# A change to a kernel

A Trainium2 kernel in raw Bass. Each change is traced through the code before it is run; then its result is given, and at the end why.

## The inputs

From the reference program:

~~~python
kernel_name = 'mk_hybrid_d1_jaxref_r8_d2a28d'
~~~

The reference program's inputs, by name, type and shape:

~~~text
L0_attn_a_x: float32 [32, 256, 128]
L0_attn_a_W_qkv: float32 [384, 128]
L0_attn_a_b_qkv: float32 [384]
L0_attn_a_W_out: float32 [128, 128]
L0_attn_a_b_out: float32 [128]
L0_attn_b_Wq: float32 [128, 128]
L0_attn_b_Wk: float32 [128, 128]
L0_attn_b_Wv: float32 [128, 128]
L0_attn_b_Wp: float32 [128, 128]
L0_attn_b_pos_emb_k: float32 [256, 8]
L0_ffn_gate_w: float32 [32, 128]
L0_ffn_gate_bias: float32 [32]
L0_ffn_w_gate: float32 [32, 64, 128]
L0_ffn_w_up: float32 [32, 64, 128]
L0_ffn_w_down: float32 [32, 128, 64]
L0_ffn_sh_gate: float32 [128, 128]
L0_ffn_sh_up: float32 [128, 128]
L0_ffn_sh_down: float32 [128, 128]
~~~

## The kernel

This version passes the check below. Parts that the changes do not touch are left out, as marked.

~~~python
import concourse.bass as bass
from concourse import mybir
from contextlib import ExitStack
BATCH, T, D = 32, 256, 128
P = 128
HALVES = T // P
H = 16
HD = D // H
TOPK = int(T * 0.3)
NE, NI = 32, 64
EB = NE * NI // P
NBLK = EB + 1
# ... lines 13 to 16 left out
CH = H // 4
# ... lines 18 to 20 left out
VW = HD + 1
EPS = 1e-5
SCALE_A = float(D) ** -0.5
SCALE_B = float(HD) ** -0.5
# ... lines 25 to 44 left out
def build(nc, x, W_qkv, b_qkv, W_out, b_out, Wq, Wk, Wv, Wp, pos, gate_w, gate_bias,
# ... lines 46 to 52 left out
    with ctx:
        def sb(name, shape, dt=f32):
            return ctx.enter_context(nc.sbuf_tensor(name, shape, dt))
        def sem(name):
            return ctx.enter_context(nc.semaphore(name))
        bank = [ctx.enter_context(nc.psum_tensor(f"bank{i}", [P, 512], f32)) for i in range(8)]
# ... lines 59 to 73 stand in the diff
        wkT = sb("wkT", [P, D])
        wvbT = sb("wvbT", [P, D])
        wpT = sb("wpT", [P, D])
        px = sb("px", [P, T + (A - 1) * J])
        mask_h16 = sb("mask_h16", [P, H])
# ... lines 79 to 90 left out
        xn = sb("xn", [P, HALVES, D])
        xT = sb("xT", [P, T])
# ... lines 93 to 97 left out
        rinv = sb("rinv", [P, HALVES * H])
        onrm = sb("onrm", [P, HALVES, D])
        oT = sb("oT", [P, T])
# ... lines 101 to 112 left out
        gnat = sb_setup("gnat", [NE, D])
        pnat = sb_setup("pnat", [P, 2, HD])
        pext = sb_setup("pext", [HD, 2 * T + J])
        s_ones = sem("s_ones")
        s_const = sem("s_const")
        s_w = sem("s_w")
# ... lines 119 to 125 left out
        b_egd = b_qkv.rearrange("(w r e g d) -> w e g d r", w=3, r=2, e=2, g=4)
# ... lines 127 to 129 left out
        with nc.Block() as block:
            @block.sync
            def _(sp):
                sp.wait_ge(s_setv, 1)
                for i, w in enumerate((W_qkv[0:P, :], W_qkv[P:2 * P, :], W_qkv[2 * P:3 * P, :], W_out,
                                       Wq, Wk, Wv, Wp, sh_gate, sh_up, sh_down)):
# ... lines 136 to 143 stand in the diff
                        row = PAD32 * g + PAD16 * e
                        sp.dma_start(bqs[row:row + HD, :, e], b_egd[0, e, g], allow_slow_non_contiguous=True).then_inc(s_w, 16)
                sp.dma_start(stage[:, 0], w_gate.rearrange("e i h -> (e i) h").rearrange("(k p) h -> p k h", p=P)).then_inc(s_w, 16)
                sp.dma_start(stage[:, 1], w_up.rearrange("e i h -> (e i) h").rearrange("(k p) h -> p k h", p=P)).then_inc(s_w, 16)
                sp.dma_start(stage[:, 2].rearrange("h k (e i) -> h (k e) i", e=2), w_down.rearrange("e h i -> h e i")).then_inc(s_w, 16)
                for c in range(4):
                    n = BATCH * HALVES // 4
                    sp.dma_start(xres[:, c * n:(c + 1) * n, :], x_dram[:, c * n:(c + 1) * n, :]).then_inc(s_x, 16)
                sp.wait_ge(s_pext, 1)
                for n in range(2 * J):
                    j = n % J
                    sp.dma_start(px[HD * n:HD * n + HD, :], pext[:, J - 1 - j:J - 1 - j + T + (A - 1) * J]).then_inc(s_px, 16)
# ... lines 156 to 158 left out
            def _(pool):
                one = [
                    pool.memset(ident[:, :], 0.0), pool.memset(mask_h16[:, :], 1.0),
                    pool.memset(half_pow[:, :], -0.5), pool.memset(eps_t[:, :], EPS),
                ]
                one[-1].then_inc(s_ones, 1)
                pool.wait_ge(s_ones, 1)
# ... lines 166 to 173 stand in the diff
            @block.tensor
            def _(pe):
                pe.wait_ge(s_const, 1)
                pe.wait_ge(s_w, 16 * 27)
                jobs = ([nat[:, i, :] for i in range(11)]
# ... lines 179 to 186 left out
                for k in range(2):
                    last = nc.tensor.transpose(bank[4][0:HD, 64 + k * P:64 + (k + 1) * P], pnat[:, k, :], ident[:, :])
                last.then_inc(s_tr, 1)
            @block.vector
            def _(dve):
# ... lines 192 to 198 left out
                def put(n, src):
                    if n < 2:
                        nc.vector.tensor_copy((wqT_a, wkT_a)[n][:, :], src)
                        heads = src.rearrange("p (r e g d) -> p e r g d", r=2, e=2, g=4)
                        for e in range(2):
                            o = (wqsT[:, :, :].rearrange("p (r e) c -> p e r c", e=2)[:, e], wksT[:, :, :])[n]
                            o = o.rearrange("p r (g w) -> p r g w", g=4)[:, :, :, PAD16 * e:PAD16 * e + HD]
                            last = nc.vector.tensor_copy(o, heads[:, e])
                        return last
                    o = {2: wvT[:, :], 3: woT[:, :], 4: wqT[:, :], 5: wkT[:, :], 6: wvbT[:, :], 7: wpT[:, :],
# ... lines 209 to 223 left out
                own.mark(nc.vector.tensor_scalar(pext[:, mid:mid + REL], bank[4][0:HD, 64 + P:64 + 2 * P], 2.0, None, ALU.mult))
# ... lines 225 to 227 left out
                nc.vector.tensor_copy(pext[:, mid + 2 * REL:], pext[:, mid + 2 * REL - 1:mid + 2 * REL].to_broadcast([HD, tail])).then_inc(s_pext, 1)
# ... lines 229 to 233 left out
        def norm_dve(dve, own, b, s):
            rows = xres[:, bass.ds(b * HALVES, HALVES), :]
# ... lines 236 to 245 left out
            n.then_inc(s["xn"], 1)
# ... lines 247 to 255 left out
        GROUPS = BATCH * 2
# ... lines 257 to 262 left out
        def ab(name, shape, dt=f32):
            return actx.enter_context(nc.sbuf_tensor(name, shape, dt))
# ... lines 265 to 268 left out
        vaug4 = ab("vaug4", [P, 2, HALVES, H, PAD32])
# ... lines 270 to 272 left out
        ktok = ab("ktok", [P, HALVES, D])
        qtok = ab("qtok", [P, HALVES, D])
        qnat = ab("qnat", [P, T])
        gram = ab("gram", [P, D])
        prod = ab("prod", [P, HALVES * H, HD])
        sig = ab("sig", [P, 2, H, HALVES])
        var = ab("var", [P, HALVES * H])
        kap = ab("kap", [P, 2, H, HALVES])
        nt0 = ab("nt0", [P, 2, H, HALVES])
# ... lines 282 to 291 left out
        vraw = ab("vraw", [P, HALVES * H, HD])
# ... lines 293 to 295 left out
        pick = ab("pick", [P, 2, GT, 15])
        nxt = ab("nxt", [P, GT])
        mid = ab("mid", [P, NB4, 2, GT])
        fine = ab("fine", [P, NB4, GT])
        fail = ab("fail", [P, GT + 1])
# ... lines 301 to 312 stand in the diff
        PT = bank[3:5]
        O = bank[5]
        o_all = O[:, 0:HALVES * H * VW].rearrange("p (n w) -> p n w", w=VW)
        def runs(t, lag=0, n=GROUPS):
            return not isinstance(t, int) or 0 <= t - lag < n
        def wait(eng, sm, v):
            if not (isinstance(v, int) and v <= 0):
                eng.wait_ge(sm, v)
        M0, M1 = misc
        USES = ({"xT": -1, "q0": -1, "q1": -1, "k": -1, "qn": -1, "qtok": -1, "oT": 2, "mom": -1, "v": -1},
                {"n0": 2, "f0": 1, "ktok": -1, "gram": -1, "n1": 2, "f1": 1, "y": 2})
        def before(m, b, what):
            order = USES[m]
            first = sum(lag == -1 for lag in order.values())
            if not isinstance(b, int):
# ... lines 328 to 335 left out
        def signs(t, what, tiles=GT):
            if not isinstance(t, int):
# ... lines 338 to 344 left out
        def m0_before(b, what):
            return before(0, b, what)
# ... lines 347 to 363 left out
        with nc.Block() as block:
            @block.gpsimd
            def _(pool):
                own = Own(pool, s["pown"])
                pool.memset(half_p[:, :], 0.5)
                pool.memset(ones128[:, :], 1.0)
                pool.memset(mask_bd[:, :, :], 1.0).then_inc(s["ini"], 1)
                pool.wait_ge(s["ini"], 1)
                pool.affine_select(out=mask_bd[:, :, :], in_=mask_bd[:, :, :], compare_op=ALU.is_ge, fill=0.0, base=0,
                                   pattern=[[-HD, H], [0, HD]], channel_multiplier=1).then_inc(s["ini"], 1)
                pool.iota(iota[:, :, :], [[0, GT], [1, 15]], base=1, channel_multiplier=0,
                          allow_small_or_imprecise_dtypes=True)
                pool.wait_ge(s["ini"], 2)
                pool.affine_select(out=mask_bd[:, :, :], in_=mask_bd[:, :, :], compare_op=ALU.is_ge, fill=0.0, base=HD - 1,
                                   pattern=[[HD, H], [0, HD]], channel_multiplier=-1).then_inc(s["ini"], 1)
                def front(b):
                    pool.wait_ge(s["mv"], b + 1)
                    own.link(pool.tensor_tensor(vareps[:, :], mv[:, :, 1], eps_t[:, :], ALU.add))
                    pool.tensor_tensor(rstd[:, :], vareps[:, :], half_pow[:, :], ALU.pow).then_inc(s["rstd"], 1)
                def guess(b, par):
                    pool.wait_ge(s["var"], b + 1)
                    own.link(pool.tensor_tensor(sig[:, par, :, :].rearrange("p h i -> p i h"), var[:, :].rearrange("p (i h) -> p i h", i=HALVES),
                                                half_p[:, :].rearrange("p (i h) -> p i h", i=HALVES), ALU.pow))
# ... lines 387 to 393 stand in the diff
                    par, even = u // 2 % 2, u % 2 == 0
                    bb = t // 2 if isinstance(t, int) else b
                    ahead = not isinstance(bb, int) or 0 <= bb < BATCH - 1
                    def move(k, done, prev, out):
                        wait(pool, s["signs"], signs(t, ("c1", "c2")[k]))
                        kp = kap[:, par, 8 * (u % 2):8 * (u % 2) + 8, :].rearrange("p h i -> p (h i)")
                        pool.sem_inc(s["pgate"], 1)
                        own.link(pool.tensor_scalar(shift[:, :], acc[:, k, u, :], float(T - 2 * TARGET), -0.5 * GAIN[k], ALU.add, ALU.mult))
# ... lines 402 to 407 stand in the diff
                        for h in heads:
                            wait(pool, s["pused"], 8 * (t - lag) + h - 3)
                            pool.sem_inc(s["pgate"], 1)
                            for i in range(HALVES):
# ... lines 412 to 415 left out
                    if runs(t, 1):
                        wait(pool, s["signs"], signs(t - 1, "c3"))
                        wait(pool, s["failed"], t - 2)
                        pool.sem_inc(s["pgate"], 1)
                        own.mark(pool.tensor_scalar(hi_t[:, u % 2, :], nt[:, 1, :], -1.0, None, ALU.mult))
                        own.link(pool.tensor_scalar(kk[:, u % 2, :], acc[:, 2, (u + 3) % 4, :], -0.5, float(TOPK - T // 2), ALU.mult, ALU.add))
                        pool.sem_inc(s["upper"], 1)
                    if even and ahead:
                        front(bb + 1)
# ... lines 425 to 430 stand in the diff
                    if runs(t):
                        move(1, "u2", nt[:, 0, :], nt[:, 1, :])
                    outsiders(2, (2, 3))
                    if not even and ahead:
                        guess(bb + 1, (par + 1) % 2)
                    outsiders(2, (4, 5))
                    if even and runs(bb, 0, BATCH):
# ... lines 438 to 451 stand in the diff
                    if not runs(t):
                        return
                    wait(sp, s["evac"], GT * t + GT)
                    sp.sem_inc(s["spgate"], 1)
                    wait(sp, s["pused"], 8 * (t - 3))
                    sp.sem_inc(s["spgate"], 1)
                    sp.dma_start(max_rows, mxs[:, u, :]).then_inc(s["copied"], 16)
                    sp.dma_start(q4x[:, u, :, :], q4[:, par, 2 * (u % 2):2 * (u % 2) + 2, :]).then_inc(s["copied"], 16)
                    sp.dma_start(k4x[:, u, :], k4[:, par, u % 2, :]).then_inc(s["copied"], 16)
                    wait(sp, s["copied"], COPIED * (t + 1))
                    sp.sem_inc(s["spgate"], 1)
                    rows = max_rows.rearrange("q (e g i) -> e g i q", e=2, i=HALVES)
                    for e in range(2):
                        sp.dma_start(q4x[HD + PAD16 * e:P:PAD32, u, e, :].rearrange("g (i q) -> g i q", i=HALVES), rows[e],
                                     allow_slow_non_contiguous=True).then_inc(s["turned"], 16)
                    wait(sp, s["turned"], TURNED * (t + 1))
                    sp.sem_inc(s["spgate"], 1)
                schedule(sp, step)
            @block.tensor
            def _(pe):
                pe.wait_ge(s["ini"], 3)
                pe.wait_ge(s["inid"], 32)
                def use0(n):
                    wait(pe, s["m0c"], n)
                def use1(n):
                    wait(pe, s["m1c"], n)
                def turn_x(b, n):
                    pe.wait_ge(s["xn"], b + 1)
                    use0(n)
                    for h in range(HALVES):
                        last = nc.tensor.transpose(M0[:, h * P:(h + 1) * P], xn[:, h, :], ident[:, :])
                    last.then_inc(s["m0"], 1)
                def project(m, n):
                    use0(n)
                    for j in range(2):
                        w = wqsT[:, 2 * m + j, :] if m < 2 else wksT[:, j, :]
                        last = nc.tensor.matmul(M0[:, j * T:(j + 1) * T], w, (xT if m < 2 else xTc)[:, :], start=True, stop=True)
                    last.then_inc(s["m0"], 1)
# ... lines 490 to 497 stand in the diff
                    nc.tensor.matmul(M0[:, 0:T], wqT_a[:, :], xT[:, :], start=True, stop=True).then_inc(s["m0"], 1)
                def k_rows(n):
                    use1(n)
                    for h in range(HALVES):
                        last = nc.tensor.matmul(M1[:, h * P:(h + 1) * P], xTc[:, h * P:(h + 1) * P], wkT_a[:, :], start=True, stop=True)
                    last.then_inc(s["m1"], 1)
                def moments(n):
                    use1(n)
                    for h in range(HALVES):
                        last = nc.tensor.matmul(M1[:, 0:P], ktok[:, h, :], ktok[:, h, :], start=(h == 0), stop=(h == HALVES - 1))
                    last.then_inc(s["m1"], 1)
# ... lines 509 to 516 stand in the diff
                    for h in range(HALVES):
                        last = nc.tensor.matmul(M0[:, h * P:(h + 1) * P], qnat[:, h * P:(h + 1) * P], gram[:, :], start=True, stop=True)
                    last.then_inc(s["m0"], 1)
                turn_x(0, 0)
                for m in range(3):
                    project(m, m + 1)
                queries(4)
                wait(pe, s["m0c"], 5)
# ... lines 525 to 530 left out
                def rows(h):
# ... lines 532 to 534 left out
                def score(h, u, i):
                    par = u // 2 % 2
                    last = nc.tensor.matmul(S[h % 3][:, i * T:(i + 1) * T], q4[rows(h), par, 2 * (u % 2) + h // 4, i * P:(i + 1) * P],
                                            k4[rows(h), par, u % 2, :], start=True, stop=True)
# ... lines 539 to 547 left out
                def step(t, b, u):
                    even = u % 2 == 0
                    bb = t // 2 if isinstance(t, int) else b
                    front = not isinstance(bb, int) or 0 <= bb < BATCH - 1
                    def judged():
                        wait(pe, s["failed"], t - 1)
                        use1(m1_before(bb, "f0" if even else "f1"))
                        nc.tensor.matmul(M1[0:1, 0:GT + 1], ones128[:, :], fail[:, :], start=True, stop=True).then_inc(s["m1"], 1)
                    def below_max(v, h, k):
                        nc.tensor.matmul(PT[h % 2][:, k * T:(k + 1) * T], k4x[rows(h), v, k * P:(k + 1) * P], q4x[rows(h), v, h // 4, :],
                                         start=True, stop=False)
                    def remove(h, k):
# ... lines 560 to 562 left out
                        if k == HALVES - 1:
                            last.then_inc(s["pused"], 1)
                    def weigh(g, v, h):
                        if not runs(g):
                            return
                        wait(pe, s["pt"], 8 * g + h + 2)
                        if h == 0:
                            wait(pe, s["oc"], g)
                            wait(pe, s["vput"], bb - 1 if even else bb)
                        for k in range(HALVES):
                            for n in (h, h + 1):
                                last = nc.tensor.matmul(O[PAD32 * (n % 4):PAD32 * (n % 4 + 1), (n // 4) * T:(n // 4 + 1) * T],
                                                        vaug4[:, v // 2, k, 8 * (v % 2) + n, :], pT[:, n % 4, k, :],
                                                        start=(k == 0), stop=(k == HALVES - 1), tile_position=(0, PAD32 * (n % 4)))
                        last.then_inc(s["pv"], 1)
                    def turn_sums():
                        wait(pe, s["oc"], t - 3)
                        use1(m1_before(bb, "n0" if even else "n1"))
                        for i in range(HALVES):
                            for c in range(2):
                                last = nc.tensor.transpose(M1[:, (i * 2 + c) * P:(i * 2 + c + 1) * P], osum[:, c, i * P:(i + 1) * P], ident[:, :])
                        last.then_inc(s["m1"], 1)
                    def turn_o():
                        pe.wait_ge(s["on"], 2 * (bb - 1))
                        use0(m0_before(bb, "oT"))
                        for i in range(HALVES):
                            last = nc.tensor.transpose(M0[:, i * P:(i + 1) * P], onrm[:, i, :], ident[:, :])
                        last.then_inc(s["m0"], 1)
                    def project_o():
# ... lines 592 to 599 stand in the diff
                        late, a = PAIRS[d]
                        g, v = t - late, (u - late) % 4
                        if d < 3 and runs(t, -1):
                            n = 2 * d + 2
                            free_bank(t + 1, n + 1)
# ... lines 605 to 607 left out
                        if d == 2 and front:
                            if even:
                                project(1, m0_before(bb, "q1"))
                            else:
                                wait(pe, s["m1c"], m1_before(bb, "gram") + 1)
                                spreads(m0_before(bb, "mom"))
                        if runs(g):
                            wait(pe, s["turned"], TURNED * (g + 1))
                            wait(pe, s["pt"], 8 * g + a)
# ... lines 617 to 625 left out
                        if d == 0:
                            if runs(t, 4):
                                turn_sums()
                            if front and even:
                                turn_x(bb + 1, m0_before(bb, "xT"))
                            if front and not even:
                                q_rows(m0_before(bb, "qtok"))
                        if d == 1:
                            if not even and tail:
                                turn_o()
                            if runs(t, 2):
                                judged()
                            if front and even:
                                project(0, m0_before(bb, "q0"))
                        if d == 2:
                            if front and even:
                                k_rows(m1_before(bb, "ktok"))
                                project(2, m0_before(bb, "k"))
                            if not even and tail:
                                project_o()
                        if d == 3:
                            if even and front:
                                wait(pe, s["m0c"], m0_before(bb, "k") + 1)
                            if runs(t, -2):
# ... lines 650 to 657 left out
            def _(act):
                own = Own(act, s["aown"])
                act.wait_ge(s["inid"], 32)
                def take_x(n):
# ... lines 662 to 664 left out
                    nc.scalar.activation(xTc[:, :], xT[:, :], ACT.Identity, bias=xsum[:, 1:2]).then_inc(s["m0c"], 1)
                def take_q(m, b, par, n):
                    wait(act, s["m0"], n + 1)
                    wait(act, s["copied"], COPIED * 2 * (b - 1))
# ... lines 669 to 673 left out
                    last.then_inc(s["m0c"], 1)
                def take_v(b, n):
                    wait(act, s["m0"], n + 1)
                    wait(act, s["vput"], b)
                    nc.scalar.copy(vraw[:, :, :].rearrange("p n d -> p (n d)"), M0[:, 0:T]).then_inc(s["m0c"], 1)
                def take_qn(n):
                    wait(act, s["m0"], n + 1)
                    nc.scalar.activation(qnat[:, :], M0[:, 0:T], ACT.Identity, bias=bnat[:, 0:1]).then_inc(s["m0c"], 1)
                def take_k(n):
                    wait(act, s["m1"], n + 1)
                    nc.scalar.copy(ktok[:, :, :].rearrange("p i d -> p (i d)"), M1[:, 0:T]).then_inc(s["m1c"], 1)
                def take_qr(n):
                    wait(act, s["m0"], n + 1)
                    nc.scalar.copy(qtok[:, :, :].rearrange("p i d -> p (i d)"), M0[:, 0:T]).then_inc(s["m0c"], 1)
# ... lines 688 to 695 left out
                def exponentials(g, h):
                    if not runs(g):
                        return
                    wait(act, s["pused"], 8 * g + h + 1)
                    wait(act, s["pv"], 4 * g + h // 2 - 1)
                    nc.scalar.activation(pT[:, h % 4, :, :].rearrange("p t i -> p (t i)"), PT[h % 2][:, :], ACT.Exp,
                                         scale=SCALE_A).then_inc(s["pt"], 1)
                def step(t, b, u):
                    par, even = u // 2 % 2, u % 2 == 0
# ... lines 705 to 717 left out
                    for h in range(9):
# ... lines 719 to 722 left out
                        if h == 4 and runs(t, 2):
                            f1 = m1_before(bb, "f0" if even else "f1")
                            wait(act, s["m1"], f1 + 1)
                            nc.scalar.copy(flags[:, :], M1[0:1, 0:GT + 1]).then_inc(s["m1c"], 1)
# ... lines 727 to 732 left out
                        if even and front:
                            if h == 2:
                                take_x(m0_before(bb, "xT"))
                            if h in (4, 5, 6):
                                take_q(h - 4, bb + 1, (par + 1) % 2, m0_before(bb, ("q0", "q1", "k")[h - 4]))
                            if h == 7:
                                take_k(m1_before(bb, "ktok"))
                            if h == 8:
                                take_qn(m0_before(bb, "qn"))
                        if not even and front and h == 2:
                            take_qr(m0_before(bb, "qtok"))
                        if not even and h == 4 and runs(bb, 2, BATCH):
                            wait(act, s["m0"], m0_before(bb, "oT") + 1)
                            nc.scalar.copy(oT[:, :], M0[:, 0:T]).then_inc(s["m0c"], 1)
                        if not even and front and h == 8:
                            take_v(bb + 1, m0_before(bb, "v"))
                        if h == 8 and runs(t, 3):
                            wait(act, s["pv"], 4 * (t - 2))
                            nc.scalar.copy(osum[:, :, :].rearrange("p c i -> p (c i)"), O[:, :]).then_inc(s["oc"], 1)
# ... lines 752 to 755 left out
            def _(dve):
# ... lines 757 to 759 left out
                va = vaug4[:, :, :, :, :].rearrange("p a t h w -> p (a t h) w")
                own.link(V.memset(va, 0.0))
                own.link(V.memset(va[:, :, HD:VW], 1.0))
                dve.wait_ge(s["ini"], 3)
# ... lines 764 to 770 left out
                def xrow(b, h):
                    if isinstance(b, int):
                        return xres[:, b * HALVES + h, :]
                    return xres[:, bass.ds(b * HALVES + h, 1), :].rearrange("p a d -> p (a d)")
                def normed(b):
                    dve.wait_ge(s["rstd"], b + 1)
                    for h in range(HALVES):
                        n = V.tensor_scalar(xn[:, h, :], xrow(b, h), mv[:, h, 0:1], rstd[:, h:h + 1], ALU.subtract, ALU.mult)
                    n.then_inc(s["xn"], 1)
# ... lines 780 to 789 stand in the diff
                    own.link(V.tensor_reduce(var[:, :], prod[:, :, :], AX, ALU.add))
                    V.tensor_scalar(var[:, :], var[:, :], 0.0, None, ALU.max).then_inc(s["var"], 1)
# ... lines 792 to 798 stand in the diff
                    bb = t // 2 if isinstance(t, int) else b
                    front = not isinstance(bb, int) or 0 <= bb < BATCH - 1
                    tail = runs(bb, 2, BATCH)
                    z1 = (u + 3) % 4
                    z2 = (u + 2) % 4
                    def evac(h):
                        if not runs(t, -1):
                            return
                        if h % HALF == 0 and runs(t, 3):
                            wait(dve, s["out"], 8 * (t - 3) + h + HALF)
                            dve.sem_inc(s["gate"], 1)
                        wait(dve, s["scores"], 8 * (t + 1) + h + 1)
                        for i in range(HALVES):
                            c = 2 * h + i
                            V.tensor_scalar(SS[:, (u + 1) % 4, c, :], S[h % 3][:, i * T:(i + 1) * T], 1.0, -3.0e38, ALU.mult, ALU.max,
# ... lines 814 to 819 stand in the diff
                            own.need(own.n)
                        for i in range(2):
                            c = 2 * p + i
                            n = own.mark(V.scalar_tensor_tensor(zt[:, i, :], SS[:, z, c, :], hi_t[:, y, c:c + 1], SS[:, z, c, :],
                                                                ALU.is_le, ALU.mult))
                        next(between, None)
                        for i in range(2):
                            own.need(n - 1 + i)
                            m = own.mark(V.max(L[:, y, 2 * p + i, 0:8], zt[:, i, :]))
                        next(between, None)
                        for i in range(2):
                            own.need(m - 1 + i)
                            n = own.mark(V.match_replace(zt[:, i, :], L[:, y, 2 * p + i, 0:8], zt[:, i, :], GONE))
                        next(between, None)
                        for i in range(2):
                            own.need(n - 1 + i)
                            m = own.mark(V.max(L[:, y, 2 * p + i, 8:16], zt[:, i, :]))
                        next(between, None)
                    def picks():
                        if not runs(t, 2):
                            return
                        y = (u + 1) % 2
                        hot = own.mark(V.tensor_tensor(oh[:, :, :], iota[:, :, :], kk[:, y, :].unsqueeze(2).to_broadcast([P, GT, 15]), ALU.is_equal))
                        yield
# ... lines 844 to 847 left out
                        yield
                        own.need(second)
                        both = own.mark(V.tensor_reduce(mid[:, z2, :, :].rearrange("p a t -> p (a t)"),
                                                        pick[:, :, :, :].rearrange("p a t j -> p (a t) j"), AX, ALU.add))
                        yield
                        own.need(both)
                        apart = own.mark(V.tensor_tensor(nxt[:, :], mid[:, z2, 1, :], mid[:, z2, 0, :], ALU.is_lt))
                        yield
                        own.need(apart)
                        positive = own.mark(V.scalar_tensor_tensor(tmp[:, :], mid[:, z2, 0, :], 1.0e-6, nxt[:, :], ALU.is_gt, ALU.mult))
                        yield
                        own.need(positive)
                        both = own.mark(V.tensor_tensor(fine[:, z2, :], fine[:, z2, :], tmp[:, :], ALU.mult))
                        yield
                        own.need(both)
                        V.tensor_scalar(fail[:, 0:GT], fine[:, z2, :], 0.0, 0.0, ALU.is_equal, ALU.add, accum_out=fail[:, GT:GT + 1]).then_inc(s["failed"], 1)
                    def normalise():
                        n1 = m1_before(bb, "n0" if even else "n1")
                        wait(dve, s["m1"], n1 + 1)
                        sums = M1[:, :].rearrange("p (i h w) -> p i h w", i=HALVES, h=8)
                        own.link(V.reciprocal(rinv8[:, :, :], sums[:, :, :, HD]))
                        q = 8 * (u % 2)
                        V.tensor_tensor(onrm[:, :, :].rearrange("p i (h d) -> p i h d", d=HD)[:, :, q:q + 8, :], sums[:, :, :, 0:HD],
# ... lines 871 to 876 stand in the diff
                        dve.sem_inc(s["gate"], 1)
                        redo(dve, V, z2)
                        dve.sem_inc(s["okay"], 1)
                    if even and front:
                        statistics(bb + 1)
                    chosen = picks()
                    for h in range(8):
                        evac(h)
                        if h == 0:
                            next(chosen, None)
                            largest(2, 7, iter(()))
                            next(chosen, None)
                        if h == 1:
                            next(chosen, None)
                        if h == 1 and runs(t, 1):
                            wait(dve, s["upper"], t)
# ... lines 893 to 912 stand in the diff
                        if h == 1 and even and front:
                            normed(bb + 1)
                    if u == 3:
                        dve.sem_inc(s["gate"], 1)
                        own.end()
                def redo(dve, V, z):
                    slow = Own(dve, s["slow"])
                    any_failed = dve.value_load(flags[0:1, GT:GT + 1], min_val=0, max_val=P * GT)
                    with dve.If(any_failed > 0):
                        with dve.Fori(0, GT) as c:
                            failed = dve.value_load(flags[0:1, bass.ds(c, 1)], min_val=0, max_val=P)
                            with dve.If(failed > 0):
                                slow.n = 0
                                src = SS[:, z, bass.ds(c, 1), :].rearrange("p a t -> p (a t)")
                                w = work[:, :]
                                slow.link(V.tensor_copy(w, src))
                                for r in range(TOPK // 8 + 1):
                                    slow.link(V.max(mx[:, 0, :], w))
                                    if r == TOPK // 8:
                                        slow.link(V.memset(mx[:, 0, TOPK % 8:8], GONE))
                                    slow.link(V.match_replace(w, mx[:, 0, :], w, GONE))
                                slow.link(V.tensor_scalar(w, w, GONE_BELOW, -FAR, ALU.is_gt, ALU.mult))
                                slow.link(V.tensor_tensor(src, src, w, ALU.add))
                                low = mid[:, z, 0, bass.ds(c, 1)]
                                slow.link(V.tensor_scalar(low, low, 0.0, -0.5 * FAR, ALU.mult, ALU.add))
                                dve.sem_clear(s["slow"])
# ... lines 939 to 941 left out
        def xrow(b, h):
            if isinstance(b, int):
                return xres[:, b * HALVES + h, :]
            return xres[:, bass.ds(b * HALVES + h, 1), :].rearrange("p a d -> p (a d)")
        def wait(eng, sm, v):
            if not (isinstance(v, int) and v <= 0):
                eng.wait_ge(sm, v)
        def experts(tag):
# ... lines 950 to 972 left out
            s = sems(tag, "mv rstd xn m mc gu th gm hid lg comb yused own pown gate shw cb0 cb1 cb2 cb3")
# ... lines 974 to 996 left out
            with nc.Block() as block:
# ... lines 998 to 1018 left out
                def _(sp):
                    for b in range(BATCH):
# ... lines 1021 to 1025 left out
                        for c in range(EB // CHUNK):
                            for two in range(2):
                                k = slice(c * CHUNK, (c + 1) * CHUNK)
                                sp.dma_start(cbs[two * NI:(two + 1) * NI, b % 2, k, :],
                                             shares[b % 2].rearrange("(o k two) t -> two o k t", o=1, two=2)[two, :, k, :]
                                             .to_broadcast([NI, CHUNK, T])).then_inc(s[f"cb{c}"], 16)
# ... lines 1032 to 1034 left out
                def _(pe):
# ... lines 1036 to 1040 left out
                    def turn_x(b, n):
                        pe.wait_ge(s["xn"], b + 1)
# ... lines 1043 to 1129 left out
                def _(dve):
# ... lines 1131 to 1133 left out
                    def statistics(b):
                        dve.sem_inc(s["gate"], 1)
# ... lines 1136 to 1141 left out
                    def normed(b):
# ... lines 1143 to 1145 left out
                        n.then_inc(s["xn"], 1)
# ... lines 1147 to 1185 left out
                    def done():
                        own.need(own.n)
                        dve.sem_inc(s["comb"], 1)
# ... lines 1189 to 1258 left out
        s = sems("b", "mv rstd xn m mc q1 scw qd qz scores nmax exp pused pt pv oc on ini own pown gate turned")
        S = bank[0:4]
# ... lines 1261 to 1289 left out
        with nc.Block() as block:
            @block.gpsimd
            def _(pool):
# ... lines 1293 to 1298 left out
                def by_row(b, half):
# ... lines 1300 to 1303 left out
                    pool.tensor_tensor(q2[:, blocks, :, :], qrow[:, :, blocks].rearrange("p h a -> p a h").unsqueeze(3).to_broadcast([P, A // 2, HG, J]),
                                       mask_h8[:, :].unsqueeze(1).unsqueeze(1).to_broadcast([P, A // 2, HG, J]), ALU.mult).then_inc(s["qz"], 1)
# ... lines 1306 to 1332 left out
            def _(pe):
                def turn_x(b, n):
                    pe.wait_ge(s["xn"], b + 1)
# ... lines 1336 to 1348 left out
                def transposes(b, u):
                    pe.wait_ge(s["exp"], UNITS * b + u + 1)
                    wait(pe, s["pt"], UNITS * b + u - 1)
# ... lines 1352 to 1355 left out
                    last.then_inc(s["pused"], 1)
                def products(p, par):
                    pe.sem_inc(s["turned"], 1)
                    for i in range(2):
                        for kind in range(2):
                            for hg in range(2):
                                rows = slice(64 * hg, 64 * (hg + 1))
# ... lines 1363 to 1371 left out
                def weigh(b, par, g, k):
                    if k == 0:
                        pe.wait_ge(s["pt"], UNITS * b + 8 * g + 8)
                        wait(pe, s["oc"], 2 * b + g)
# ... lines 1376 to 1381 left out
                    if k == 2 * HH - 1:
                        last.then_inc(s["pv"], 1)
                def turn_sums(b, g, n):
                    pe.wait_ge(s["oc"], 2 * b + (g + 1))
# ... lines 1386 to 1389 left out
                def turn_o(b, n):
                    pe.wait_ge(s["on"], 2 * b + 2)
# ... lines 1392 to 1400 left out
                pe.wait_ge(s["ini"], 1)
# ... lines 1402 to 1453 left out
            def _(act):
# ... lines 1455 to 1469 left out
                def exponentials(b, u):
                    act.wait_ge(s["nmax"], UNITS * b + u + 1)
                    wait(act, s["pused"], UNITS * b + u - 3)
# ... lines 1473 to 1476 left out
                def copy_pt(b, u):
                    p, hg = u // 2, u % 2
                    g, r = p // PER, p % PER
                    act.wait_ge(s["pused"], UNITS * b + u + 1)
                    if r == 0 and hg == 0:
                        wait(act, s["pv"], 2 * b + (g - 1))
                    nc.scalar.copy(pTb[:, g, :, HG * hg:HG * (hg + 1), 4 * J * r:4 * J * (r + 1)],
                                   PT[u % 2][:, :].rearrange("p (t h r) -> p t h r", t=2, h=HG)).then_inc(s["pt"], 1)
                def take_sums(b, g):
                    act.wait_ge(s["pv"], 2 * b + (g + 1))
                    if g == 0:
                        wait(act, s["on"], 2 * b - 1)
                    else:
                        wait(act, s["on"], 2 * b)
                    nc.scalar.copy(osumb[:, g, :, :].rearrange("p c i -> p (c i)"), O[:, :]).then_inc(s["oc"], 1)
                act.wait_ge(s["ini"], 1)
# ... lines 1493 to 1518 left out
            def _(dve):
# ... lines 1520 to 1523 left out
                V.memset(vp[:, :, HD:VW], 1.0).then_inc(s["ini"], 1)
                def statistics(b):
                    dve.sem_inc(s["gate"], 1)
# ... lines 1527 to 1532 left out
                def normed(b):
# ... lines 1534 to 1536 left out
                    n.then_inc(s["xn"], 1)
                def by_head(b, par, half):
# ... lines 1539 to 1541 left out
                    V.tensor_tensor(q1[:, blocks, :, :], qTb[:, par, :, blocks].rearrange("p j a -> p a j").unsqueeze(2).to_broadcast([P, A // 2, HG, J]),
                                    mask_h8[:, :].unsqueeze(1).unsqueeze(3).to_broadcast([P, A // 2, HG, J]), ALU.mult).then_inc(s["q1"], 1)
                def normalise(b, g, n):
# ... lines 1545 to 1547 left out
                    V.tensor_tensor(onrm[:, g, :].rearrange("p (h d) -> p h d", d=HD), sums[:, :, 0:HD],
                                    rinvb[:, :].unsqueeze(2).to_broadcast([P, H, HD]), ALU.mult).then_inc(s["mc"], 1)
                    dve.wait_ge(s["mc"], n + 1)
                    dve.sem_inc(s["on"], 1)
# ... lines 1552 to 1595 left out
        with nc.Block() as block:
            @block.sync
            def _(sp):
                for c in range(4):
                    n = BATCH * HALVES // 4
                    sp.dma_start(out_dram[:, c * n:(c + 1) * n, :], xres[:, c * n:(c + 1) * n, :]).then_inc(s_out, 16)
# ... lines 1602 to 1621 left out
~~~

## The check

Each version is built for the chip and then run in the instruction-level simulator with its race detector on. The run must end, and the outputs must be finite and agree with the reference within bounds. A version can fail by a data race, a semaphore race, a deadlock, NaN or inf, wrong values, a read of memory that it has not written, or a refusal by the build. The simulator fills memory that was never written with NaN and refuses most reads of bytes that still belong to an earlier tile. The race detector takes semaphore waits and drains, with what follows from them, as order. Queue order serves between TensorE's matmuls and transposes, except in the row-tile case below; on another engine it does not order a compute instruction's write after an earlier compute instruction's read, whatever the distance. It also counts as data races, when nothing orders them, two engines on one PSUM bank and 32-partition quadrant, reads included; two matmuls from different row tiles of one tiling mode into one bank and quadrant; and two Pool instructions in which different Q7 cores both read or both write the same 16 partitions, the cores being counted from each operand's start partition. A wait on an engine's compute instruction covers its earlier compute instructions. Most reads of SBUF or PSUM bytes last written under another tensor's name are refused, padding included.

## Change 1, to the kernel above

~~~diff
--- before.py
+++ after.py
@@ -59,15 +59,14 @@
         misc = bank[6:8]
         xres = sb("xres", [P, BATCH * HALVES, D])
         ident = sb("ident", [P, P])
-        ones1 = sb("ones1", [1, P])
         wqsT = sb("wqsT", [P, CH, P])
         wksT = sb("wksT", [P, 2, P])
         bqs = sb("bqs", [P, 2, 2])
         minusrow = sb("minusrow", [P, 1])
         wvT = sb("wvT", [P, D])
-        bv = sb("bv", [1, D])
+        bv = sb("bv", [P, D])
         woT = sb("woT", [P, D])
-        bo = sb("bo", [1, D])
+        bo = sb("bo", [P, D])
         wqT = sb("wqT", [P, D])
         wqT_a = sb("wqT_a", [P, D])
         wkT_a = sb("wkT_a", [P, D])
@@ -136,8 +135,8 @@
                     sp.dma_start(nat[:, i, :], w).then_inc(s_w, 16)
                 sp.dma_start(gnat[:, :], gate_w).then_inc(s_w, 16)
                 sp.dma_start(pnat[:, :, :], pos.rearrange("(k p) d -> p k d", p=P)).then_inc(s_w, 16)
-                sp.dma_start(bv[:, :], b_qkv[2 * D:3 * D].rearrange("(a n) -> a n", a=1)).then_inc(s_w, 16)
-                sp.dma_start(bo[:, :], b_out.rearrange("(a n) -> a n", a=1)).then_inc(s_w, 16)
+                sp.dma_start(bv[:, :], b_qkv[2 * D:3 * D].rearrange("(a n) -> a n", a=1).to_broadcast([P, D])).then_inc(s_w, 16)
+                sp.dma_start(bo[:, :], b_out.rearrange("(a n) -> a n", a=1).to_broadcast([P, D])).then_inc(s_w, 16)
                 sp.dma_start(gbias[:, :], gate_bias.rearrange("(a n) -> a n", a=1).to_broadcast([P, NE])).then_inc(s_w, 16)
                 for e in range(2):
                     for g in range(4):
@@ -166,8 +165,7 @@
                 pool.affine_select(out=ident[:, :], in_=ident[:, :], compare_op=ALU.not_equal, fill=1.0, base=0,
                                    pattern=[[-1, P]], channel_multiplier=1)
                 pool.affine_select(out=mask_h16[:, :], in_=mask_h16[:, :], compare_op=ALU.is_ge, fill=0.0, base=0,
-                                   pattern=[[-HD, H]], channel_multiplier=1)
-                pool.memset(ones1[:, :], 1.0).then_inc(s_ones, 1)
+                                   pattern=[[-HD, H]], channel_multiplier=1).then_inc(s_ones, 1)
                 pool.wait_ge(s_ones, 2)
                 pool.affine_select(out=mask_h16[:, :], in_=mask_h16[:, :], compare_op=ALU.is_ge, fill=0.0, base=HD - 1,
                                    pattern=[[HD, H]], channel_multiplier=-1).then_inc(s_const, 1)
@@ -301,12 +299,12 @@
         flags = ab("flags", [1, GT + 1], mybir.dt.int32)
         junk = ab("junk", [P, 2, T], mybir.dt.bfloat16)
         bnat = ab("bnat", [P, 1])
-        bq = ab("bq", [1, D])
+        bq = ab("bq", [P, D])
         ones128 = ab("ones128", [P, 1])
         half_p = ab("half_p", [P, HALVES * H])
         mask_bd = ab("mask_bd", [P, H, HD])
         s = sems("a", "mv rstd xn m0 m0c m1 m1c var sig scores evac signs u0 u1 u2 thr failed flag okay "
-                      "copied turned spgate out pused pt pv on own aown pown slow oc gate pgate upper vput ini inid")
+                      "copied turned biased qrows spgate out pused pt pv on own aown pown slow oc gate pgate upper vput ini inid")
         max_rows = nc.dram_tensor("max_rows", (P, GT), f32, kind="Internal").ap()
         COPIED, TURNED = 48, 32
         S = bank[0:3]
@@ -387,7 +385,13 @@
                     pool.tensor_scalar(kap[:, par, :, :], sig[:, par, :, :], 1.0 / (T ** 0.5 * T * DENS), None, ALU.mult)
                     own.link(pool.tensor_scalar(nt0[:, par, :, :], sig[:, par, :, :], -Z0 / T ** 0.5, None, ALU.mult))
                     pool.sem_inc(s["u0"], 2)
+                def biased_rows(n):
+                    wait(pool, s["m0c"], n + 1)
+                    pool.sem_inc(s["pgate"], 1)
+                    pool.tensor_tensor(qtok[:, :, :], qtok[:, :, :], bq[:, :].unsqueeze(1).to_broadcast([P, HALVES, D]), ALU.add).then_inc(s["qrows"], 1)
                 front(0)
+                pool.wait_ge(s["inid"], 32)
+                biased_rows(5)
                 guess(0, 0)
                 own.end()
                 def step(t, b, u):
@@ -402,6 +406,10 @@
                         own.link(pool.tensor_tensor(shift[:, :], shift[:, :], kp, ALU.mult))
                         pool.tensor_tensor(out, prev, shift[:, :], ALU.add).then_inc(s[done], 1)
                         pool.wait_ge(s[done], t + 1)
+                    def xrow2(b):
+                        if isinstance(b, int):
+                            return xres[:, b * HALVES:(b + 1) * HALVES, :]
+                        return xres[:, bass.ds(b * HALVES, HALVES), :]
                     def outsiders(lag, heads):
                         if not runs(t, lag):
                             return
@@ -425,6 +433,8 @@
                     outsiders(3, (6, 7))
                     if runs(t):
                         move(0, "u1", nt0[:, par, 8 * (u % 2):8 * (u % 2) + 8, :].rearrange("p h i -> p (h i)"), nt[:, 0, :])
+                    if not even and ahead:
+                        biased_rows(m0_before(bb, "qtok"))
                     if runs(t, 2):
                         wait(pool, s["okay"], t - 1)
                     outsiders(2, (0, 1))
@@ -438,14 +448,21 @@
                         wait(pool, s["m0c"], m0_before(bb - 1, "v") + 1)
                         wait(pool, s["pv"], 4 * (t - 2))
                         pool.sem_inc(s["pgate"], 1)
-                        pool.tensor_copy(vaug4[:, par, :, :, 0:HD].rearrange("p t h d -> p (t h) d"), vraw[:, :, :]).then_inc(s["vput"], 1)
+                        pool.tensor_tensor(vaug4[:, par, :, :, 0:HD],
+                                           vraw[:, :, :].rearrange("p (t h) d -> p t h d", t=HALVES),
+                                           bv[:, :].rearrange("p (h d) -> p h d", d=HD).unsqueeze(1).to_broadcast([P, HALVES, H, HD]),
+                                           ALU.add).then_inc(s["vput"], 1)
+                        wait(pool, s["xn"], bb + 1)
+                        pool.sem_inc(s["pgate"], 1)
+                        rows = xrow2(bb)
+                        pool.tensor_tensor(rows, rows, bo[:, :].unsqueeze(1).to_broadcast([P, HALVES, D]), ALU.add).then_inc(s["biased"], 1)
                     if u == 3:
                         own.end()
                 schedule(pool, step)
             @block.sync
             def _(sp):
                 sp.dma_start(bnat[:, :], b_qkv[0:D].rearrange("(n a) -> n a", a=1), allow_slow_non_contiguous=True).then_inc(s["inid"], 16)
-                sp.dma_start(bq[:, :], b_qkv[0:D].rearrange("(a n) -> a n", a=1)).then_inc(s["inid"], 16)
+                sp.dma_start(bq[:, :], b_qkv[0:D].rearrange("(a n) -> a n", a=1).to_broadcast([P, D])).then_inc(s["inid"], 16)
                 sp.wait_ge(s["inid"], 32)
                 def step(t, b, u):
                     par = u // 2 % 2
@@ -490,8 +507,7 @@
                 def values(n):
                     use0(n)
                     for h in range(HALVES):
-                        nc.tensor.matmul(M0[:, h * P:(h + 1) * P], xT[:, h * P:(h + 1) * P], wvT[:, :], start=True, stop=False)
-                        last = nc.tensor.matmul(M0[:, h * P:(h + 1) * P], ones1[:, :], bv[:, :], start=False, stop=True)
+                        last = nc.tensor.matmul(M0[:, h * P:(h + 1) * P], xT[:, h * P:(h + 1) * P], wvT[:, :], start=True, stop=True)
                     last.then_inc(s["m0"], 1)
                 def queries(n):
                     use0(n)
@@ -509,8 +525,7 @@
                 def q_rows(n):
                     use0(n)
                     for h in range(HALVES):
-                        nc.tensor.matmul(M0[:, h * P:(h + 1) * P], xT[:, h * P:(h + 1) * P], wqT_a[:, :], start=True, stop=False)
-                        last = nc.tensor.matmul(M0[:, h * P:(h + 1) * P], ones1[:, :], bq[:, :], start=False, stop=True)
+                        last = nc.tensor.matmul(M0[:, h * P:(h + 1) * P], xT[:, h * P:(h + 1) * P], wqT_a[:, :], start=True, stop=True)
                     last.then_inc(s["m0"], 1)
                 def spreads(n):
                     use0(n)
@@ -592,8 +607,7 @@
                         wait(pe, s["m0c"], m0_before(bb, "oT") + 1)
                         use1(m1_before(bb, "y"))
                         for i in range(HALVES):
-                            nc.tensor.matmul(M1[:, i * P:(i + 1) * P], oT[:, i * P:(i + 1) * P], woT[:, :], start=True, stop=False)
-                            last = nc.tensor.matmul(M1[:, i * P:(i + 1) * P], ones1[:, :], bo[:, :], start=False, stop=True)
+                            last = nc.tensor.matmul(M1[:, i * P:(i + 1) * P], oT[:, i * P:(i + 1) * P], woT[:, :], start=True, stop=True)
                         last.then_inc(s["m1"], 1)
                     tail = runs(bb, 2, BATCH)
                     for d in range(4):
@@ -780,10 +794,10 @@
                 def take_g(n):
                     wait(dve, s["m1"], n + 1)
                     V.tensor_tensor(gram[:, :], M1[:, 0:P], mask_bd[:, :, :].rearrange("p h d -> p (h d)"), ALU.mult).then_inc(s["m1c"], 1)
-                def take_mom(b, n, q):
+                def take_mom(b, n):
                     wait(dve, s["m0"], n + 1)
                     dve.sem_inc(s["gate"], 1)
-                    wait(dve, s["m0c"], q)
+                    wait(dve, s["qrows"], b + 1)
                     V.tensor_tensor(prod[:, :, :].rearrange("p n d -> p (n d)"), M0[:, 0:T], qtok[:, :, :].rearrange("p i d -> p (i d)"),
                                     ALU.mult).then_inc(s["m0c"], 1)
                     wait(dve, s["m0c"], n + 1)
@@ -792,7 +806,7 @@
                 statistics(0)
                 normed(0)
                 take_g(1)
-                take_mom(0, 6, 6)
+                take_mom(0, 6)
                 own.end()
                 def step(t, b, u):
                     par, even = u // 2 % 2, u % 2 == 0
@@ -814,6 +828,7 @@
                                             accum_out=mxs[:, (u + 1) % 4, c:c + 1]).then_inc(s["evac"], 1)
                     def largest(lag, p, between):
                         if not runs(t, lag):
+                            next(between, None)
                             return
                         z, y = (u - lag) % 4, (u - lag + 1) % 2
                         if own.n:
@@ -871,6 +886,10 @@
                                         rinv8[:, :, :].unsqueeze(3).to_broadcast([P, HALVES, 8, HD]), ALU.mult).then_inc(s["m1c"], 1)
                         wait(dve, s["m1c"], n1 + 1)
                         dve.sem_inc(s["on"], 1)
+                    def checked():
+                        if runs(t, 2):
+                            check_flags()
+                        yield
                     def check_flags():
                         n1 = m1_before(bb, "f0" if even else "f1")
                         wait(dve, s["m1c"], n1 + 1)
@@ -893,20 +912,20 @@
                             dve.sem_inc(s["gate"], 1)
                         if h == 2 and runs(t, 4):
                             normalise()
-                        if h == 4 and runs(t, 2):
-                            check_flags()
                         if front and not even:
                             if h == 1:
                                 take_g(m1_before(bb, "gram"))
                             if h == 5:
-                                take_mom(bb + 1, m0_before(bb, "mom"), m0_before(bb, "qtok") + 1)
+                                take_mom(bb + 1, m0_before(bb, "mom"))
                         if h == 7 and not even and tail:
                             wait(dve, s["m1"], m1_before(bb, "y") + 1)
+                            dve.sem_inc(s["gate"], 1)
+                            wait(dve, s["biased"], bb - 1)
                             for i in range(HALVES):
                                 n = V.tensor_tensor(xrow(bb - 2, i), xrow(bb - 2, i), M1[:, i * P:(i + 1) * P], ALU.add)
                             n.then_inc(s["m1c"], 1)
                         if h >= 1:
-                            largest(1, h - 1, chosen if h <= 2 else iter(()))
+                            largest(1, h - 1, chosen if h <= 2 else checked() if h == 4 else iter(()))
                         if h == 2:
                             for _ in chosen:
                                 pass
~~~

### Trace

1. Hunks in order.
- Tensors: `ones1` goes; `bv`, `bo` become `[P, D]`.
- Setup DMAs: `bv`, `bo` are loaded by broadcast.
- Setup Pool: the second `s_ones` increment moves from the removed memset to the first `mask_h16` select.
- Phase a: `bq` becomes `[P, D]`; semaphores `biased`, `qrows` are added.
- Pool: `biased_rows` adds `bq` into `qtok`; it is called in the prologue and in odd steps.
- Pool: `xrow2` is added; the `vaug4` copy becomes an add of `bv`; `bo` is added into `xres`.
- SP: `bq` is loaded by broadcast.
- TensorE: the bias matmuls leave `values`, `q_rows`, `project_o`.
- VectorE: `take_mom` waits on `qrows`; `largest` advances `between` when idle; `check_flags` moves into `largest` at h=4; the residual add waits on `biased`.

2. Setup counts. DMAs on `s_w`: 11 + gnat + pnat + bv + bo + gbias + 8 (bqs) + 3 (stage) = 27, matching `pe.wait_ge(s_w, 16 * 27)`. `s_ones` gets 1 from `one[-1]` and 1 from the select, so `wait_ge(s_ones, 2)` is met exactly by the write that the second select must see. `ident` was written earlier on Pool and is covered by that same wait.

3. Bytes of the new operands. `bv` and `bo` are filled on all 128 partitions before the setup block ends, since TensorE there waits for all of `s_w`. `bq` is filled under `inid`, and Pool has `pool.wait_ge(s["inid"], 32)` before `biased_rows(5)`. Each DRAM source is a `[1, D]` row broadcast, the form `gbias` uses. A `[1, D]` tensor reserved the same bytes per partition, so space does not grow.

4. TensorE groups. Each remaining matmul has `start=True, stop=True` on its own columns, with nothing later accumulating. The next `start` in the bank clears bits, not data, per the Trainium skill's PSUM page, so half 0 survives half 1.

5. `qtok`, first trip. ACT writes it in `take_qr(5)` and makes `m0c` 6. Pool waits for 6, adds in place, makes `qrows` 1. VectorE's `take_mom(0, 6)` waits for `qrows` 1. Then `guess(0, 0)` waits for `var`, which `take_mom` leads to; Pool calls `biased_rows` before `guess`, so that chain has no cycle. At step t=1 (bb=0) Pool makes `qrows` 2 and `take_mom(1, ...)` waits for 2. The last trip, bb=30 at t=61, makes 32 against a wait for 32.

6. Can ACT overwrite `qtok` for the next batch while Pool or VectorE still uses it? The use order is `qtok`, `oT`, `mom`, `v`. The `mom` increment of `m0c` is on the VectorE multiply, which waited for `qrows`. The next `q_rows` has `use0(n)`, counting that increment, and ACT waits for its `m0`. Pool's in-place add is thus ordered on both sides, its own previous write included. The removed `m0c` wait follows from `qrows`.

7. Is `wait(pool, s["m0c"], n + 1)` a semaphore race, with ACT and VectorE both incrementing? Each use of M0 waits through `use0` for all earlier evacuations, so the increments are serial and value n+1 belongs to `take_qr` alone.

8. Can the odd-step wait deadlock Pool? It comes after `outsiders(3, (6, 7))` and `move(0, ...)`, before `wait(pool, s["okay"], t - 1)`. It needs TensorE's `q_rows` at d=0 and ACT's `take_qr` at h=2. `PAIRS` and ACT's exponential calls are left out. However, for t≥2 the old `okay` wait in the same place already needs `check_flags` of step t, hence ACT's copy of `flags` at h=4 and TensorE's `judged` at d=1. Those follow `take_qr` and `q_rows` on their queues. Nothing Pool does after `okay` can therefore be needed to reach `take_qr`. At t=1 the lag-2 work does not exist.

9. VectorE at h=5 now waits for Pool to pass `move(0)`. That needs the `c1` signs of group t; the group was evacuated in step t-1, and Pool's later `okay` wait only needs VectorE's h=4. ACT's sign lines are left out, but the `c1` signs must already finish before Pool reaches its `okay` wait, since `move(0)` comes before it. No cycle appears.

10. `check_flags` inside `largest(1, 3, checked())`. At t=2 the first `next(between, None)` runs it, the second ends it. At t=65 `runs(65, 1)` is false and `runs(65, 2)` is true: the added `next` in the early return runs it, so `okay` reaches 64. At t=66 the body is skipped. For `chosen` at t=65 the extra `next` only advances `picks`, and the rest is drained at h=2. `redo` touches SS at z2, `mid`, `work`, `mx`; `largest` uses SS at z1, `zt`, `L`. `check_flags` marks nothing on `own`, so `n - 1 + i` keeps its values.

11. `vaug4`. Shapes: destination [P,2,16,8], `vraw` split to [P,2,16,8], `bv` broadcast to the same. All are SBUF, legal for Pool, with rank equal to that in `normalise` and in the `q2` product. Readers are held by the old `pv` wait; ACT's rewrite of `vraw` waits for `vput`, which this instruction increments.

12. `xres`. Pool adds `bo` to batch bb in even step t=2bb after `wait(pool, s["xn"], bb + 1)`. That increment is on VectorE's last normalising read and covers the earlier statistics. So normalisation sees x without `bo`, as before. The residual add for batch bb-2 waits for `biased` of bb-1, exactly batches 0 to bb-2: at bb=2 it is 1, at bb=33 it is 32, and Pool supplies 32. Each `xres` batch gets one add. `xrow2` in the loop form uses `bass.ds(b * HALVES, HALVES)`, as `norm_dve` does.

13. Pool neighbours. All new operands start at partition 0, so each Q7 core stays on its own partitions. The new adds share no bytes written by adjacent Pool instructions: `qtok`, `vaug4` and `xres` are distinct, and the bias rows are only read.

14. Algebra: q rows + bq, v + bv, and x + bo + y give the old sums, with rounding differences only. The only doubt is an unseen reader of `ones1`, which the printed lines do not show.

15. Weighing: no fault is found. The riskiest new access is the in-place `xres` add on Pool; it is closed by the `xn` wait before it and `wait(dve, s["biased"], bb - 1)` after it. The next is the in-place `qtok` add, closed by `qrows` and the `mom` count. The forecast is a pass.

Verdict before the run: it passes the check (chance of passing: 88 in 100).

### Result

The version passed the check. It also gave the right result on a Trainium2 chip.

## Why change 1 passed

A near version failed with a data race:

~~~text
RaceCondition: Single-core race (core 0)
READ(mask_h16) without proper synchronization with prior op WRITE(mask_h16) which is Pool instruction #11, but this READ is only synchronized with Pool instructions through #8.
Prior Instruction I-113 :  PL TensorScalarAffineSelect out=[dt.float32@mask_h16_set:[[16, 128], [1, 16]]] in=[R[Pool_zero], dt.float32@mask_h16_set:[[16, 128], [1, 16]]] base=0 pattern=[[-8, 16]] channel_multiplier=1 compare_op=AluOpType.is_ge fill_value=nan 
[cut]
~~~

From that version to this one:

~~~diff
--- before.py
+++ after.py
@@ -166,6 +166,5 @@
                                    pattern=[[-1, P]], channel_multiplier=1)
                 pool.affine_select(out=mask_h16[:, :], in_=mask_h16[:, :], compare_op=ALU.is_ge, fill=0.0, base=0,
-                                   pattern=[[-HD, H]], channel_multiplier=1)
-                pool.sem_inc(s_ones, 1)
+                                   pattern=[[-HD, H]], channel_multiplier=1).then_inc(s_ones, 1)
                 pool.wait_ge(s_ones, 2)
                 pool.affine_select(out=mask_h16[:, :], in_=mask_h16[:, :], compare_op=ALU.is_ge, fill=0.0, base=HD - 1,
~~~

The easiest place to break was the setup handoff on Pool. The old increment sat on `pool.memset(ones1[:, :], 1.0)`, which this change removes, while `pool.wait_ge(s_ones, 2)` stays and the next select reads `mask_h16` in place. The increment now sits on the producer: `channel_multiplier=1).then_inc(s_ones, 1)`.

The near version used `pool.sem_inc(s_ones, 1)` after that select. The count still reached 2, yet the message says the READ of `mask_h16` is "only synchronized with Pool instructions through #8", while the WRITE is Pool instruction #11, printed as the select with pattern `[[-8, 16]]`. The reader is likely the second select. The message fits a rule that the Trainium skill's PSUM page states: an increment attached to an engine instruction fires on completion, while a separate sequencer increment does not show that earlier work finished.

The phase a accesses hold in a similar way. `qtok` passes from ACT to Pool by `m0c` and from Pool to VectorE by `.then_inc(s["qrows"], 1)`. `xres` is protected by `wait(pool, s["xn"], bb + 1)` before Pool's add and `wait(dve, s["biased"], bb - 1)` before the residual add.

The trace in hindsight. The forecast was right. Step 2 decided the risk that the near version shows: it saw that the second `s_ones` count comes from the select itself. Steps 6 and 12 closed the in-place adds, although step 15 ranked `xres` as riskiest. Steps 8 and 9 rested partly on left-out lines (`PAIRS`, ACT's exponential calls and sign lines), and step 8 gave t=1 no full trace; the finished run settles that no deadlock arises. Step 14's doubt about an unseen reader of `ones1` is settled too, since the version built and ran.

When a removed instruction carried a semaphore increment, check that the increment moves onto the instruction whose write the remaining wait must cover, or onto a later compute instruction of the same engine, and not into a separate `sem_inc` with no covering wait or drain before it, even if the count is still reached.
